# A change to a kernel

A Trainium2 kernel in raw Bass. Each change is traced through the code before it is run; then its result is given, and at the end why.

## The inputs

From the reference program:

~~~python
kernel_name = 'mk_gnn_resnorm_d4_gnn_r32_26a0b7'
~~~

The reference program's inputs, by name, type and shape:

~~~text
x: float32 [3125, 128]
src: int32 [100000]
dst: int32 [100000]
edge_attr_16: float32 [100000, 16]
edge_weight1: float32 [100000, 1]
L0_gnn_q_w0: float32 [128, 128]
L0_gnn_q_b0: float32 [128]
L0_gnn_k_w0: float32 [128, 128]
L0_gnn_k_b0: float32 [128]
L0_gnn_v_w0: float32 [128, 128]
L0_gnn_v_b0: float32 [128]
L0_gnn_s_w0: float32 [128, 128]
L0_gnn_s_b0: float32 [128]
L0_gnn_q_w1: float32 [128, 128]
L0_gnn_q_b1: float32 [128]
L0_gnn_k_w1: float32 [128, 128]
L0_gnn_k_b1: float32 [128]
L0_gnn_v_w1: float32 [128, 128]
L0_gnn_v_b1: float32 [128]
L0_gnn_s_w1: float32 [128, 128]
L0_gnn_s_b1: float32 [128]
L1_gnn_W: float32 [128, 256]
L1_gnn_b: float32 [128]
L2_gnn_W_enc: float32 [128, 128]
L2_gnn_b_enc: float32 [128]
L2_gnn_W_ee: float32 [16, 128]
L2_gnn_b_ee: float32 [128]
L2_gnn_eps: float32 [3]
L2_gnn_W1: float32 [3, 128, 128]
L2_gnn_b1: float32 [3, 128]
L2_gnn_bn_gamma: float32 [3, 128]
L2_gnn_bn_beta: float32 [3, 128]
L2_gnn_bn_mean: float32 [3, 128]
L2_gnn_bn_var: float32 [3, 128]
L2_gnn_W2: float32 [3, 128, 128]
L2_gnn_b2: float32 [3, 128]
L3_gnn_W: float32 [128, 128]
L3_gnn_b: float32 [128]
L3_gnn_a: float32 [256]
L3_gnn_ln_w: float32 [128]
L3_gnn_ln_b: float32 [128]
~~~

## The kernel

This version passes the check below. Parts that the changes do not touch are left out, as marked.

~~~python
from contextlib import ExitStack
import concourse.bass as bass
from concourse import mybir
F32 = mybir.dt.float32
I32 = mybir.dt.int32
BF, F16 = mybir.dt.bfloat16, mybir.dt.float16
ALU = mybir.AluOpType
ACT = mybir.ActivationFunctionType
AX_X = mybir.AxisListType.X
P = 128
N = 3125
E = 100000
# ... lines 13 to 55 left out
def later(eng, sem, value):
    if not isinstance(value, int) or value > 0:
        eng.wait_ge(sem, value)
def build(nc, a, out):
    ctx = ExitStack()
    with ctx:
# ... lines 62 to 78 left out
        psum = ctx.enter_context(nc.psum_tensor("psum", [P, 8 * 512], F32))
        bank = [psum[:, i * 512:(i + 1) * 512] for i in range(8)]
# ... lines 81 to 137 left out
        rows_of, in_all, before = (small[:, 740 + k * NT:740 + (k + 1) * NT] for k in range(3))
# ... lines 139 to 536 left out
        def conv_edges(layer, slot_in, loc_in, q_in):
            with ExitStack() as ph:
# ... lines 539 to 551 left out
                prod = [here(512) for _ in range(2)]
                va = [here(4 * W).rearrange("p (k f) -> p k f", f=W) for _ in range(2)]
                hot = [here(512) for _ in range(2)]
                run = here(8 * W).rearrange("p (i f) -> p i f", f=W)
                key_hot, lo_hot = ([here(8 * P // 2).bitcast(BF) for _ in range(2)] for _ in range(2))
                run_out = dma_sems("item_out0", "item_out1")
                setup, hotT_done, q_done, prod_done, alpha_done, alpha_T, scanned, ends_done, ex_done, ex_T, shared, va_done, den_done, hot_done, item_done, run_done = fresh(
                    ph, "conv_setup", "hotT_done", "q_done", "prod_done", "alpha_done", "alpha_T", "scanned", "ends_done", "ex_done", "ex_T",
                    "shared", "va_done", "den_done", "hot_done", "item_done", "run_done")
                snap_out = dma_sems("snap_out0", "snap_out1")
                hots_c, mm_c, snapped = fresh(ph, "count_hots", "count_mm", "snapped")
                first_c = layer * CH2
                counted_at = lambda t: range(CH2 * t // BATCHES, CH2 * (t + 1) // BATCHES) if 0 <= t < BATCHES else range(0)
                region = lambda i: bank[4 + i % 4 // 2][:, i % 2 * PAIR:i % 2 * PAIR + W]
                by_item = lambda t: t.rearrange("p (i s h) -> p s i h", s=2, h=HEADS)
                with nc.Block() as block:
                    @block.gpsimd
                    def _(pool):
                        nc.gpsimd.iota(row_p, pattern=[[0, 1]], base=0, channel_multiplier=1, allow_small_or_imprecise_dtypes=True).then_inc(setup, 1)
                        nc.gpsimd.iota(row_d, pattern=[[1, P]], base=0, channel_multiplier=0, allow_small_or_imprecise_dtypes=True).then_inc(setup, 1)
                        for b in range(FIRST, BATCHES):
                            if b >= SLOTS:
                                pool.wait_ge(va_done, b - SLOTS + 1)
                            kv_rows(b, slot_in)
                        pool.wait_ge(va_done, (BATCHES - 1) // SLOTS * SLOTS + 4)
                        nc.gpsimd.iota(node_row, pattern=[[1, NT], [NT, P]], base=0, channel_multiplier=0, allow_small_or_imprecise_dtypes=True).then_inc(setup, 1)
                        pool.wait_ge(setup, 4)
                    @block.sync
                    def _(sp):
                        for t in range(-14, BATCHES + BEHIND + 3):
                            k = (t + 11) // 4
                            if (t + 11) % 4 == 0 and 2 <= k < 2 * GI:
                                sp.wait_ge(hotT_done, k - 1)
                                sp.dma_start(loc_row[k % 2], loc_of(k)).then_inc(loc_in[k % 2], 16)
                            for n in counted_at(t - 2):
                                if n % 8 == 7:
                                    sp.wait_ge(snapped, n + 1)
                                    for lo, hi in ((0, 112), (112, 125)):
                                        sp.dma_start(snap_flat[lo:hi, first_c + n - 7:first_c + n + 1, :], snaps[lo:hi, (n - 7) % 16 * P:(n % 16 + 1) * P].rearrange("p (j l) -> p j l", l=P)).then_inc(snap_out[n // 8 % 2], 16)
                            j = (t - BEHIND - 2) // 2
                            if t % 2 == 0 and 0 <= j < IT // 4:
                                sp.wait_ge(run_done, 4 * j + 4)
                                sp.dma_start(item_tab[4 * j * P:4 * (j + 1) * P, :].rearrange("(i p) f -> p i f", p=P), run[:, j % 2 * 4:j % 2 * 4 + 4, :]).then_inc(run_out[j % 2], 16)
                        for h in range(2):
                            sp.wait_ge(run_out[h], 16 * IT // 8)
                            sp.wait_ge(snap_out[h], 32 * CH2 // 16)
                    @block.scalar
                    def _(act):
                        def snapshot(n):
                            act.wait_ge(mm_c, n + 1)
                            if n % 8 == 0:
                                later(act, snap_out[n // 8 % 2], 32 * (n // 16))
                            nc.scalar.copy(snaps[0:125, n % 16 * P:(n % 16 + 1) * P], bank[7][0:125, 0:P]).then_inc(snapped, 1)
                        for t in range(BATCHES + BEHIND):
                            turn = list(counted_at(t - 1))
                            g = (t - 1) // 8 - 1
                            if (t - 1) % 8 == 0 and 0 <= g < GI:
                                act.wait_ge(ex_T, g + 1)
                                later(act, va_done, 8 * (g - 1))
                                nc.scalar.copy(by_item(share[g % 2]), bank[3][:, 0:PAIR].rearrange("p (s i h) -> p s i h", s=2, h=HEADS)).then_inc(shared, 1)
                            for n in turn[0:2]:
                                snapshot(n)
                            g = t // 8 - 1
                            if t % 8 == 0 and 0 <= g < GI:
                                act.wait_ge(scanned, 3 * g + 3)
                                nc.scalar.copy(ends[:, 2 * g:2 * g + 2], seg[:, ::PAIR - 1]).then_inc(ends_done, 1)
                                later(act, ex_T, g)
                                nc.scalar.activation(ex, gap, ACT.Exp, scale=SCALE).then_inc(ex_done, 1)
                            b = t - BEHIND
                            if b >= 0:
                                act.wait_ge(shared, b // 8 + 1)
                                later(act, item_done, 2 * b - 2)
                                nc.scalar.copy(va[b % 2][:, :, D:], share[b // 8 % 2][:, b % 8 * 32:(b % 8 + 1) * 32].rearrange("p (k h) -> p k h", h=HEADS)).then_inc(den_done, 1)
                            for n in turn[2:]:
                                snapshot(n)
                    @block.tensor
                    def _(pe):
                        def windows_of(b):
                            return nc.values_load_multi_w_load_instructions(q_at[0:1, 2 * b:2 * b + 4], engines=(mybir.EngineType.PE,), min_val=0, max_val=(NWIN - 1) * 3 * D,
                                                                            skip_runtime_bounds_check_because="the list of windows is capped when it is made")[1]
# ... lines 632 to 638 stand in the diff
                                    ins_ = nc.tensor.matmul(bank[b % 2][:, k * P:(k + 1) * P], hot_T[b // 4 % 2][:, (b % 4 * 4 + k) * P:(b % 4 * 4 + k + 1) * P],
                                                            q3[:, j * D:(3 * NWIN - 2 + j) * D][:, bass.ds(at, D)], start=j == 0, stop=j == 2)
                            if i == 1:
                                ins_.then_inc(q_done, 1)
                        def tally(n):
                            pe.wait_ge(hots_c, n // 8 * 2 + 2)
                            later(pe, snapped, n)
                            nc.tensor.matmul(bank[7][:, 0:P], key_hot[n // 8 % 2][:, n % 8::8], lo_hot[n // 8 % 2][:, n % 8::8],
                                             start=first_c + n == 0, stop=True, skip_group_check=True).then_inc(mm_c, 1)
                        if layer > 0:
                            nc.tensor.matmul(bank[7][:, 0:P], ident[:, :], snaps[:, 15 * P:16 * P], start=True, stop=True, skip_group_check=True)
                        pe.wait_ge(q_in, 32)
                        at = windows_of(0)
                        for i in range(2):
                            ask(0, i, at[i])
                        for t in range(BATCHES + BEHIND):
                            turn = list(counted_at(t - 1))
                            g = (t - 1) // 8 - 1
                            if (t - 1) % 8 == 0 and 0 <= g < GI:
                                pe.wait_ge(ex_done, g + 1)
                                later(pe, shared, g)
                                for s in range(2):
                                    ins_ = nc.tensor.transpose(bank[3][:, s * P:(s + 1) * P], ex[:, s * P:(s + 1) * P], ident[:, :])
                                ins_.then_inc(ex_T, 1)
                            for n in turn[0:1]:
                                tally(n)
                            if t + 1 < BATCHES:
                                ask(t + 1, 0, at[(t + 1) % 2 * 2])
                            for n in turn[1:2]:
                                tally(n)
                            if t + 1 < BATCHES:
                                ask(t + 1, 1, at[(t + 1) % 2 * 2 + 1])
                            g = t // 8 - 1
                            if t % 8 == 0 and 0 <= g < GI:
                                pe.wait_ge(alpha_done, 8 * g + 8)
                                later(pe, scanned, 3 * g)
                                for s in range(2):
                                    ins_ = nc.tensor.transpose(bank[2][:, s * P:(s + 1) * P], alpha[g % 2][:, s * P:(s + 1) * P], ident[:, :])
                                ins_.then_inc(alpha_T, 1)
                            for n in turn[2:3]:
                                tally(n)
                            b = t - BEHIND
                            if b >= 0:
                                pe.wait_ge(va_done, b + 1)
                                pe.wait_ge(den_done, b + 1)
                                pe.wait_ge(hot_done, b + 1)
                                for i in range(2):
                                    later(pe, run_done, 2 * b - 2)
                                    for s in range(2):
                                        k = 2 * i + s
                                        ins_ = nc.tensor.matmul(region(2 * b + i), hot[b % 2][:, k * P:(k + 1) * P], va[b % 2][:, k, :], start=s == 0, stop=s == 1)
                                    ins_.then_inc(item_done, 1)
                                    if i == 0:
                                        for n in turn[3:]:
                                            tally(n)
                            elif turn[3:]:
                                tally(turn[3])
                            if t % 2 == 0 and t + 2 < BATCHES:
                                at = windows_of(t + 2)
                    @block.vector
                    def _(dve):
                        nc.vector.memset(run[:, 7, :], 0.0).then_inc(setup, 1)
                        dve.wait_ge(setup, 3)
                        def one_hots_T(k):
                            dve.wait_ge(loc_in[k % 2], 16 * (k // 2 + 1))
                            later(dve, q_done, 4 * k - 4)
                            nc.vector.tensor_scalar(hot_T[k % 2], loc_row[k % 2], row_p, None, ALU.is_equal).then_inc(hotT_done, 1)
                        def count_hots(m):
                            later(dve, mm_c, 8 * m - 8)
                            for hot_, digit in ((key_hot, key_c), (lo_hot, lo_c)):
                                nc.vector.tensor_tensor(hot_[m % 2].rearrange("p (l j) -> p l j", j=8), digit[:, first_c + 8 * m:first_c + 8 * m + 8].unsqueeze(1).to_broadcast([P, P, 8]),
                                                        lanes, ALU.is_equal).then_inc(hots_c, 1)
                        one_hots_T(0)
                        one_hots_T(1)
                        for t in range(BATCHES + BEHIND + 1):
                            b = t - BEHIND
                            if t < BATCHES:
                                dve.wait_ge(slot_in[t % SLOTS], 64 * (t // SLOTS + 1))
                                dve.wait_ge(q_done, t + 1)
                                later(dve, alpha_done, t - 1)
                                nc.vector.tensor_tensor(prod[t % 2].rearrange("p (k c) -> p k c", c=D), bank[t % 2][:, :].rearrange("p (k c) -> p k c", c=D),
                                                        kv[:, t % SLOTS, :, 0:D], ALU.mult).then_inc(prod_done, 1)
# ... lines 721 to 726 left out
                            if t < BATCHES:
                                dve.wait_ge(prod_done, t + 1)
# ... lines 729 to 919 left out
        def conv_linear(layer, source, slot_in, loc_in, q_in, scale_of=None, joined=None):
# ... lines 921 to 925 left out
            with ExitStack() as ph:
                pads, cast, rest = fresh(ph, "q_pads", "q_cast", "q_rest")
                kv_in, qs_in, step, joined_done, tr_done, copied, mm_done, evac, tab_out = fresh(
                    ph, "kv_w_in", "qs_w_in", "node_step", "joined_done", "tr_done", "copied", "mm_done", "evac", "tab_out")
                turned = area(38600, NT * D)
                thirds_of = [area(B1 + 19700 + 768 * k, 768).bitcast(BF).rearrange("p (t k d) -> p t k d", k=3, d=D) for k in range(3)]
                with nc.Block() as block:
# ... lines 933 to 980 left out
                    def _(pe):
# ... lines 982 to 989 left out
                        def products(q, lo, hi, at, cols):
# ... lines 991 to 994 left out
                            ins_.then_inc(mm_done, 1)
# ... lines 996 to 1011 left out
                    def _(dve):
                        link = Chain(dve, step)
                        def kv_out(q):
                            lo, hi = pairs[q]
                            dve.wait_ge(mm_done, q + 1)
# ... lines 1017 to 1031 left out
                        def four_out(q, g, dst, at):
                            lo, hi = QUADS[g]
                            dve.wait_ge(mm_done, q + 1)
# ... lines 1035 to 1053 left out
        def norm_linear(loads, joined, work3, scale_of=None, h_table=False, counts_to=None, early=EARLY, scores=None):
            mean, var, inv, root = (col25[:, k * NT:(k + 1) * NT] for k in range(4))
            last = len(QUADS)
            with ExitStack() as ph:
                w_in, step, centre, squared, varied, rooted, normed, tr_done, copied, mm_done, evac, h_ready, tab_out = fresh(
                    ph, "w_in", "norm_step", "centre", "squared", "varied", "rooted", "normed", "tr_done", "copied", "mm_done", "evac", "h_ready", "tab_out")
# ... lines 1060 to 1064 left out
                with nc.Block() as block:
# ... lines 1066 to 1080 left out
                    def _(act):
# ... lines 1082 to 1086 left out
                        for n in range(last + 1):
# ... lines 1088 to 1096 left out
                            if n > 0:
                                lo, hi = QUADS[n - 1]
                                act.wait_ge(tr_done, n)
                                later(act, scored if scores else mm_done, n - 2)
# ... lines 1101 to 1106 left out
                    def _(pe):
                        for g, (lo, hi) in enumerate(QUADS):
# ... lines 1109 to 1121 left out
                            ins_.then_inc(mm_done, 1)
# ... lines 1123 to 1128 left out
                    def _(dve):
# ... lines 1130 to 1145 left out
                        def product_out(g):
# ... lines 1147 to 1149 left out
                            dve.wait_ge(mm_done, g + 1)
# ... lines 1151 to 1199 left out
        w_blocks, w_loaded = area(38600, 8 * D), area(39624, 8 * D)
        RUN = 16
        run = area(10000, RUN * D)
        ea_nat = area(10000 + RUN * D + NT * P + 176, J * EA)
        ea_in, = dma_sems("ea_in")
        assert 10000 + RUN * D + NT * P + 176 + J * EA <= o and J % RUN == 0
        h_plus = area(3200, NT * D)
        h_plus3 = h_plus.rearrange("p (t d) -> p t d", d=D)
        agg_d = area(0, NT * D).rearrange("p (t d) -> p t d", d=D)
        b_edge = bias[:, 3 * D:4 * D]
        takes = area(10000 + RUN * D, NT * P)
        colB = small[:, 700:708]
        ROWS_NAT = P * J
        def natural_parts(tile, flat, cols):
            whole = flat[0:(P - 1) * J * cols].rearrange("(p j) -> p j", j=J * cols)
            yield tile[0:112, :], whole[0:112, :]
            yield tile[112:P - 1, :], whole[112:P - 1, :]
            yield tile[P - 1:P, 0:JTAIL * cols], flat[(P - 1) * J * cols:E * cols].rearrange("(p j) -> p j", p=1)
        UNIT = 8
        UNITS = J // UNIT
        RING, DEEP, ROWS = 6, 3, 4
        edge_in = dma_sems(*[f"edge_slot{k}" for k in range(RING)])
        run_out = dma_sems(*[f"run_out{k}" for k in range(ROWS)])
        agg_in = dma_sems(*[f"agg_in{g}" for g in range(len(QUADS))])
        def gine_edges(layer):
            with ExitStack() as ph:
                of_slot = lambda k: layer * ((UNITS - 1 - k) // RING + 1)
                of_row = lambda k: layer * ((UNITS - 1 - k) // ROWS + 1)
                before_step, counts_read, totalled, in_all_done, tr_done, copied, spread, mm_done, z_done, m_done, carried, run_done, row_done = fresh(
                    ph, "before_step", "counts_read", "totalled", "in_all_done", "tr_done", "copied", "spread", "mm_done", "z_done", "m_done", "carried", "run_done", "row_done")
                got = [area(k * UNIT * D, UNIT * D) for k in range(RING)]
                sums_ft = [area(6400 + k * UNIT * D, UNIT * D) for k in range(DEEP)]
                inner_x = [area(40048 + k * UNIT * D // 2, UNIT * D // 2).bitcast(BF) for k in range(DEEP)]
                rows_out = [t[:, k * UNIT * D:(k + 1) * UNIT * D] for t in (run, ring) for k in range(2)]
                ea_T = [ring[:, 2 * UNIT * D + k * P:2 * UNIT * D + (k + 1) * P] for k in range(DEEP)]
                msg = [psum[:, k * UNIT * D:(k + 1) * UNIT * D] for k in range(DEEP)]
                with nc.Block() as block:
                    @block.gpsimd
                    def _(pool):
                        for j in range(UNITS):
                            later(pool, z_done, j - RING + 1)
                            for k in range(UNIT):
                                nc.gpsimd.indirect_dma_start(
                                    out=got[j % RING][:, k * D:(k + 1) * D], out_offset=None, in_=h_tab,
                                    in_offset=bass.IndirectOffsetOnAxis(ap=src_nat[:, UNIT * j + k:UNIT * j + k + 1], axis=0)).then_inc(edge_in[j % RING], 16)
                    @block.sync
                    def _(sp):
                        for j in range(UNITS):
                            sp.wait_ge(row_done, j + 1)
                            sp.dma_start(run_rows[:, UNIT * j * D:UNIT * (j + 1) * D], rows_out[j % ROWS]).then_inc(run_out[j % ROWS], 16)
                        for k in range(ROWS):
                            sp.wait_ge(run_out[k], 16 * (of_row(k) + (UNITS - 1 - k) // ROWS + 1))
                    @block.scalar
                    def _(act):
                        def rows(j):
                            act.wait_ge(run_done, j + 1)
                            later(act, run_out[j % ROWS], 16 * (of_row(j % ROWS) + j // ROWS))
                            nc.scalar.copy(rows_out[j % ROWS].rearrange("p (t f) -> p f t", f=D), sums_ft[j % DEEP].rearrange("p (f t) -> p f t", t=UNIT)).then_inc(row_done, 1)
                        for j in range(UNITS + 2):
                            if j < UNITS:
                                act.wait_ge(tr_done, j + 1)
                                later(act, mm_done, j - DEEP + 1)
                                nc.scalar.copy(ea_T[j % DEEP], bank[6 + j % 2][:, 0:P]).then_inc(copied, 1)
                                later(act, run_done, j - DEEP + 1)
                                nc.scalar.copy(inner_x[j % DEEP].rearrange("p (f t) -> p f t", t=UNIT), inner[:, UNIT * j:UNIT * (j + 1)].unsqueeze(1).to_broadcast([P, D, UNIT])).then_inc(spread, 1)
                            if j > 1:
                                rows(j - 2)
                    @block.tensor
                    def _(pe):
                        def turn(j):
                            later(pe, copied, j - 1)
                            nc.tensor.transpose(bank[6 + j % 2][:, 0:P], ea_nat[:, j * P:(j + 1) * P], ident[:, :]).then_inc(tr_done, 1)
                        if layer == 0:
                            pe.wait_ge(totalled, 1)
                            nc.tensor.matmul(bank[5][:, 0:1], upper[:, :], in_all[:, 0:1], start=True, stop=True).then_inc(in_all_done, 1)
                            pe.wait_ge(ea_in, 16 * 4)
                        turn(0)
                        turn(1)
                        for j in range(UNITS):
                            if layer == 0 and j == 2:
# ... lines 1280 to 1288 stand in the diff
                    def _(dve):
                        by_feature = lambda t: t.rearrange("p (f t) -> p f t", t=UNIT)
                        def carry_in(j):
                            dve.wait_ge(m_done, j + 1)
                            if j > 0:
                                dve.wait_ge(run_done, j)
                                nc.vector.scalar_tensor_tensor(msg[j % DEEP][:, ::UNIT], sums_ft[(j - 1) % DEEP][:, UNIT - 1::UNIT], same_nat[:, UNIT * j:UNIT * j + 1],
                                                               msg[j % DEEP][:, ::UNIT], ALU.mult, ALU.add).then_inc(carried, 1)
                        def sums(j):
                            later(dve, carried, j)
                            dve.wait_ge(spread, j + 1)
                            later(dve, row_done, j - DEEP + 1)
                            nc.vector.tensor_tensor_scan(sums_ft[j % DEEP], inner_x[j % DEEP], msg[j % DEEP], 0.0, ALU.mult, ALU.add).then_inc(run_done, 1)
                        if layer == 0:
                            link = Chain(dve, before_step)
                            nc.vector.tensor_reduce(in_all[:, 0:1], edges_of, AX_X, ALU.add).then_inc(totalled, 1)
                            link(nc.vector.tensor_scalar(takes, takes, colB[:, 3:4], None, ALU.is_equal))
                            link(nc.vector.tensor_tensor_scan(before, edges_of, edges_of, 0.0, ALU.add, ALU.max))
                            dve.wait_ge(in_all_done, 1)
                            nc.vector.tensor_copy(in_all[:, 1:2], bank[5][:, 0:1]).then_inc(counts_read, 1)
                            dve.wait_ge(counts_read, 1)
                            link(nc.vector.tensor_scalar(before, before, in_all[:, 1:2], -1.0 - ROWS_NAT, ALU.add, ALU.add))
                            link(nc.vector.scalar_tensor_tensor(before, edges_of, 0.0, before, ALU.is_gt, ALU.mult))
                            link(nc.vector.tensor_scalar(last_idx[:, :], before, float(ROWS_NAT), None, ALU.add))
                        for j in range(UNITS + 1):
                            if j < UNITS:
                                dve.wait_ge(edge_in[j % RING], 16 * UNIT * (of_slot(j % RING) + j // RING + 1))
                                dve.wait_ge(mm_done, j + 1)
                                nc.vector.tensor_tensor(by_feature(msg[j % DEEP]), by_feature(msg[j % DEEP]),
                                                        got[j % RING].rearrange("p (t f) -> p f t", f=D), ALU.add).then_inc(z_done, 1)
                            if j > 0:
                                carry_in(j - 1)
                            if j < UNITS:
                                dve.wait_ge(z_done, j + 1)
                                nc.vector.scalar_tensor_tensor(by_feature(msg[j % DEEP]), by_feature(msg[j % DEEP]), 0.0,
                                                               weight_nat[:, UNIT * j:UNIT * (j + 1)].unsqueeze(1).to_broadcast([P, D, UNIT]), ALU.max, ALU.mult).then_inc(m_done, 1)
                            if j > 0:
                                sums(j - 1)
        bn = sb("bn", 5 * 3)
        bnc = sb("bnc", 4 * 3)
        epsb = sb("epsb", 4)
        def gine_nodes(layer):
            with ExitStack() as ph:
                w_in, step, tails_T, summed, carry_mm, carry_ready, norm_step, root, z_ready, z_done, copied, m1_done, y_done, m2_done, biased, h_ready, tab_out = fresh(
                    ph, "w_in", "node_step", "tails_T", "tails_summed", "carry_mm", "carry_ready", "norm_step", "root", "z_ready", "z_done", "copied", "m1_done", "y_done",
                    "m2_done", "biased", "h_ready", "tab_out")
                tails, c_t, carry_w = ring[:, 0:P + 1], ring[:, 400:400 + P], ring[:, 800:800 + D]
                w1, w2 = bias[:, D:2 * D], bias[:, 2 * D:3 * D]
                scale, shift = bnc[:, 0:1], bnc[:, 1:2]
                pick = lambda k: bn[:, 3 * k + layer:3 * k + layer + 1]
                z_T = [ring[:, 1200 + 512 * k:1200 + 512 * (k + 1)] for k in range(2)]
                y_T = [ring[:, 2400 + 512 * k:2400 + 512 * (k + 1)] for k in range(2)]
                z_work3 = area(6800, NT * D).rearrange("p (t d) -> p t d", d=D)
                with nc.Block() as block:
                    @block.sync
                    def _(sp):
                        sp.dma_start(w1, a["L2_W1"][layer]).then_inc(w_in, 16)
                        sp.dma_start(w2, a["L2_W2"][layer]).then_inc(w_in, 16)
                        sp.dma_start(bias[:, 0:D], a["L2_b2"][layer:layer + 1, :].to_broadcast([P, D])).then_inc(w_in, 16)
                        if layer < 2:
                            for g, (lo, hi) in enumerate(QUADS):
                                sp.wait_ge(h_ready, g + 1)
                                sp.dma_start(table(h_tab)[:, lo:hi, :], h_plus3[:, lo:hi, :]).then_inc(tab_out, 16)
                            sp.wait_ge(tab_out, 16 * len(QUADS))
                    @block.gpsimd
                    def _(pool):
                        for t in range(NT):
                            nc.gpsimd.indirect_dma_start(out=agg_d[:, t, :], out_offset=None, in_=run_tab,
                                                         in_offset=bass.IndirectOffsetOnAxis(ap=last_idx[:, t:t + 1], axis=0)).then_inc(agg_in[t // 4], 16)
                    @block.vector
                    def _(dve):
                        link = Chain(dve, step)
                        nc.vector.memset(tails[:, 0:1], 0.0)
                        nc.vector.tensor_scalar(bnc[:, 2:3], pick(3), LN_EPS, None, ALU.add).then_inc(norm_step, 1)
                        link(nc.vector.tensor_scalar(epsb[:, 3:4], epsb[:, layer:layer + 1], 1.0, None, ALU.add))
                        dve.wait_ge(tails_T, 1)
                        link(nc.vector.tensor_tensor(tails[:, 1:P], bank[6][:, 0:P - 1], link_row[:, 1:P], ALU.mult))
                        nc.vector.tensor_tensor_scan(c_t, cont_row[:, :], tails[:, 0:P], 0.0, ALU.mult, ALU.add).then_inc(summed, 1)
                        dve.wait_ge(carry_mm, 1)
                        nc.vector.tensor_copy(carry_w, bank[7][:, 0:D]).then_inc(carry_ready, 1)
# ... lines 1369 to 1389 left out
                    def _(act):
# ... lines 1391 to 1393 left out
                        for g, (lo, hi) in enumerate(QUADS):
                            n = (hi - lo) * D
                            act.wait_ge(z_done, g + 1)
# ... lines 1397 to 1405 left out
                    def _(pe):
# ... lines 1407 to 1411 left out
                        def turn(g):
# ... lines 1413 to 1417 left out
                            ins_.then_inc(z_done, 1)
# ... lines 1419 to 1459 left out
        def by_src(feat, attention, cin):
            with ExitStack() as ph:
                diff, own_ready, mm_done, e_ready, least = fresh(ph, "diff", "own_ready", "mm_done", "e_ready", "least")
# ... lines 1463 to 1466 left out
                with nc.Block() as block:
                    @block.gpsimd
                    def _(pool):
                        for v in range(EARLY_GAT if attention else EARLY, NT + 5):
                            later(pool, mm_done, v - R + 1)
# ... lines 1472 to 1489 left out
                    def _(dve):
# ... lines 1491 to 1521 left out
                        def spread_out():
                            link(nc.vector.memset(same_nat[:, 0:1], 0.0))
                            dve.wait_ge(we_in, 16 * 14)
                            link(nc.vector.tensor_copy(w_blocks.rearrange("p (f t) -> p f t", t=UNIT), w_loaded.rearrange("p (t f) -> p f t", f=D)))
# ... lines 1526 to 1572 left out
                    def _(pe):
                        for n in range(NT):
# ... lines 1575 to 1580 left out
                            ins_.then_inc(mm_done, 1)
# ... lines 1582 to 1597 left out
        def turn_back(per_tile, after, attributes=False):
# ... lines 1599 to 1799 left out
~~~

## The check

Each version is built for the chip and then run in the instruction-level simulator with its race detector on. The run must end, and the outputs must be finite and agree with the reference within bounds. A version can fail by a data race, a semaphore race, a deadlock, NaN or inf, wrong values, a read of memory that it has not written, or a refusal by the build. The simulator fills memory that was never written with NaN and refuses most reads of bytes that still belong to an earlier tile.

## Change 1, to the kernel above

~~~diff
--- before.py
+++ after.py
@@ -632,7 +632,7 @@
                         def ask(b, i, at):
                             if i == 0:
                                 pe.wait_ge(hotT_done, b // 4 + 1)
-                                later(pe, prod_done, b - 1)
+                                later(pe, prod_done, b)
                             for s in range(2):
                                 k = 2 * i + s
                                 for j in range(3):
@@ -1280,9 +1280,9 @@
                                 pe.wait_ge(counts_read, 1)
                             pe.wait_ge(copied, j + 1)
                             later(pe, run_done, j - DEEP + 1)
-                            for k in range(2):
-                                ins_ = nc.tensor.matmul(bank[2 * (j % DEEP) + k][:, :], ea_T[j % DEEP], w_blocks[:, k * 512:(k + 1) * 512], start=True, stop=True)
-                            ins_.then_inc(mm_done, 1)
+                            nc.tensor.matmul(bank[2 * (j % DEEP)][:, :], ea_T[j % DEEP], w_blocks[:, 0:512], start=True, stop=True)
+                            later(pe, z_done, j)
+                            nc.tensor.matmul(bank[2 * (j % DEEP) + 1][:, :], ea_T[j % DEEP], w_blocks[:, 512:1024], start=True, stop=True).then_inc(mm_done, 1)
                             if j + 2 < UNITS:
                                 turn(j + 2)
                     @block.vector
~~~

### Trace

1. Hunk one, in `ask` of `conv_edges`: for `i == 0` the PE wait on `prod_done` goes from `b - 1` to `b`; the target is `bank[b % 2]`. Hunk two, in `gine_edges`, tensor queue: the two-trip loop over `k` becomes two written-out matmuls into `bank[2 * (j % DEEP)]` and `bank[2 * (j % DEEP) + 1]`, with `later(pe, z_done, j)` between them. `mm_done` is still raised by the second.

2. Hunk one, data side. `prod_done` rises once per batch, at the DVE multiply that reads `bank[t % 2]`; `dve.wait_ge(prod_done, t + 1)` agrees with that count. Refilling `bank[b % 2]` needs the multiply of batch b-2, thus value b-1. The new value b is stronger and includes it. For b=0 and b=1 the waits are none and 1; for b=50 the wait is 50, where 49 was needed. No ordering is lost.

3. Can the stronger wait close a cycle? PE trip t issues `ask(t + 1, 0, ...)`, now waiting for prod(t). prod(t) waits `q_done` t+1, raised by `ask(t, 1)` in PE trip t-1 (or before the loop for t=0). At t=0: `ask(1, 0)` waits 1; prod(0) needs `ask(0, 1)`, already issued. At t=50: `ask(51, 0)` waits 51; prod(50) needs `q_done` 51, from `ask(50, 1)` in PE trip 49. The last ask, b=BATCHES-1, waits BATCHES-1 and gets it from prod(BATCHES-2). The direct chain does not loop.

4. Other things prod(t) needs: `slot_in`, whose gathers wait on `va_done` of far older batches, and `alpha_done` t-1, from batch t-2. Before it on the DVE queue stand the tails of earlier trips. A cycle would need a tail of trip t-1 or earlier to wait on PE work after `ask(t + 1, 0)` in trip t. The candidate is `alpha_T`, issued at t=8g+8 after that ask. PE needs `alpha_done` 8g+8 there, and ACT's copy of `ends` waits `scanned` in its own trip 8g+8. If DVE scans in trip 8g+8, prod(8g+8) stands at the head of that trip and is already past. The lines holding the scans, and the calls of `count_hots` and `one_hots_T` in the loop, are left out, so their trips cannot be fixed; nothing printed puts such a wait ahead of prod(8g+8).

5. The item path: PE trip t waits `va_done` b+1 only after both asks. prod(t) is the first DVE work in trip t, so a DVE tail of trip t-1 can ask for PE work of trip t-1, which precedes `ask(t + 1, 0)` in queue order. That work is reachable because the ask in trip t-1 waits only for prod(t-1).

6. Hunk two, operands. `w_blocks` has 8*D = 1024 columns, so 0:512 and 512:1024 are the old k=0 and k=1 slices. Each output is 512 fp32, one bank. For j=0,1,2,3 the pairs are 0/1, 2/3, 4/5, 0/1, as before. The Trainium skill (TensorE: Matmul & The Clock Gate) says matmuls complete in program order, so `mm_done` on the second covers the first as well.

7. Is a bank rewritten too early? `later(pe, run_done, j - DEEP + 1)` still stands before both. At j=3 it waits 1, so sums(0), last reader of `msg[0]`, is done. At j=2 of layer 0, `counts_read` still guards bank 5. `ea_T` reuse waits `mm_done` j-2 on ACT, still meaning both matmuls of j-3 finished.

8. Does `z_done` ever fail to reach j? z(j-1) needs `mm_done` j, from PE trip j-1, and gathered rows. For j=0 the wait vanishes; for j=1, z(0) follows `mm_done` 1. For j=5, z(4) follows z(3), carry_in(2), m(3), sums(2) on DVE. sums(2) needs `spread` 3, from ACT trip 2, and no `row_done`, since j-DEEP+1 is 0. ACT trip 2 needs `tr_done` 3, issued in PE trip 0. At the last trip the wait is UNITS-1, met by z(UNITS-2). Gather reuse waits z(j-6), older still. The wait is met every time.

9. Is the extra waiter a semaphore race? `z_done` is raised only by the in-order DVE add, one per unit, and `later` waits for exactly j of those increments. No other engine raises it in this phase.

10. Both edits only add waiting. The riskiest is the tightened `prod_done` wait, closed in the printed lines by prod(t) standing first in the DVE trip and needing only `q_done` t+1. The remaining doubt is the unprinted place of the alpha scans, which could only make a deadlock. The forecast is a pass.

Verdict before the run: it passes the check (chance of passing: 88 in 100).

### Result

The version passed the check.

## Why change 1 passed

A near version failed with a data race:

~~~text
PsumBankConflict: PSUM bank conflict (core 0): PE WRITE(psum) and the earlier PE WRITE(psum) both use PSUM bank 0, partitions 0-31, and nothing orders them: the earlier instruction is PE instruction #9268 and engine PE is only synchronized with PE instructions through #9266. PSUM collision: two Tensor Engine matmuls from different row tiles (stationary operands at SBUF partitions 0 and 32, tiling mode 32x128) write the same PSUM bank quadrant (partitions 0-127 and 0-127) without ordering. The PE array runs different row tiles of one tiling mode concurrently; on trn2 this is NRT error 1004 (PSUM_COLLISION) at 4 or more fp32 columns per matmul and silently wrong sums at 1-2 columns.
[cut]
~~~

From that version to this one:

~~~diff
--- before.py
+++ after.py
@@ -633,5 +633,5 @@
                             if i == 0:
                                 pe.wait_ge(hotT_done, b // 4 + 1)
-                                later(pe, prod_done, b - 1)
+                                later(pe, prod_done, b)
                             for s in range(2):
                                 k = 2 * i + s
@@ -1281,12 +1281,7 @@
                             pe.wait_ge(copied, j + 1)
                             later(pe, run_done, j - DEEP + 1)
-                            for k in range(2):
-                                if k == 1:
-                                    later(pe, z_done, j)
-                                for r in range(4):
-                                    two = lambda t: t.rearrange("p (f t) -> p f t", t=UNIT)[:, :, 2 * r:2 * r + 2]
-                                    ins_ = nc.tensor.matmul(two(bank[2 * (j % DEEP) + k][:, :]), ea_T[j % DEEP][32 * r:32 * r + 32, :],
-                                                            two(w_blocks[32 * r:32 * r + 32, k * 512:(k + 1) * 512]), start=True, stop=True)
-                            ins_.then_inc(mm_done, 1)
+                            nc.tensor.matmul(bank[2 * (j % DEEP)][:, :], ea_T[j % DEEP], w_blocks[:, 0:512], start=True, stop=True)
+                            later(pe, z_done, j)
+                            nc.tensor.matmul(bank[2 * (j % DEEP) + 1][:, :], ea_T[j % DEEP], w_blocks[:, 512:1024], start=True, stop=True).then_inc(mm_done, 1)
                             if j + 2 < UNITS:
                                 turn(j + 2)
~~~

The gine rewrite could most easily break in how each PSUM bank is filled. `nc.tensor.matmul(bank[2 * (j % DEEP)][:, :], ea_T[j % DEEP], w_blocks[:, 0:512], ...)` uses all 128 partitions of `ea_T`, so one matmul writes the whole bank and no second row tile exists. The other half goes to `bank[2 * (j % DEEP) + 1]`.

The near version issued four matmuls per bank from `ea_T[j % DEEP][32 * r:32 * r + 32, :]`. Their columns were disjoint, but their stationary operands began at different partitions. Its message names partitions 0 and 32, mode 32x128, bank 0: likely r=0 and r=1 of a trip using bank 0. The PSUM page states the rule: different row tiles may not access one bank at the same time, and software must order them. Disjoint columns do not help. The near version also had `later(pe, z_done, j)`, which stands between the two banks and orders nothing among the four r.

In the new version `run_done` still guards bank reuse three trips later. `later(pe, z_done, j)` is satisfiable, because the only matmul count that z(j-1) waits for is `mm_done` j, raised in trip j-1; its gathered rows and the DVE work queued before it need nothing later from PE. The tightened `prod_done` wait b includes the needed b-1 and is met by batch b-1, whose `ask` was issued before.

On a chip. No chip run of this version is shown, and a pass in the simulator leaves that open.

The trace in hindsight. Steps 6 to 8 decided it: same slices and banks as before, bank reuse guarded by `run_done`, and the `z_done` wait met by a batch already issued. The counts recompute: `prod_done` 50 against 49, `run_done` 1 at j=3, z(j-6) for gather reuse. Two steps say too much with the word only: in step 5 the ask also waits `hotT_done`, and in step 10 prod(t) also waits `slot_in` and `alpha_done`, as step 4 lists. Neither changes the verdict. For `mm_done`, step 6 rests on program order alone, and it never asks whether two row tiles share a bank, which is the risk the near run exposed; with full 128-partition operands it does not arise. Step 4 leaned on left-out scan, `count_hots` and `one_hots_T` lines; the pass settles that doubt for the simulator.

To carry over. When matmuls are split or merged over contraction partitions, check the start partition of each stationary operand: different row tiles of one tiling mode writing the same PSUM bank quadrant need ordering, even on disjoint columns, while one full-height matmul per bank avoids the conflict.
